# A change to a kernel

A Trainium2 kernel in raw Bass for eight cores. Each change is traced through the code before it is run; then its result is given, and at the end why.

## The inputs

From the reference program:

~~~python
kernel_name = 'mk_seq_preln_d1_jaxref_2048_41bc7e'
def setup_inputs(seed: int = 0):
    np.random.seed(seed)
    _w = jnp.asarray
    def _L0_attn_setup():
        import jax, jax.numpy as jnp
        import numpy as np
        B, S, DIM = (2, 2048, 2048)
        H, HD = (16, 128)
        WIN = 512
        ROPE_BASE = 10000.0
        INIT_STD = 0.02
        def _rope(x, cos, sin):
            x1 = x[..., 0::2]
            x2 = x[..., 1::2]
            c = cos[None, None]
            s = sin[None, None]
            r1 = x1 * c - x2 * s
            r2 = x1 * s + x2 * c
            return jnp.stack([r1, r2], axis=-1).reshape(x.shape)
        key = jax.random.key(seed)
        ks = jax.random.split(key, 5)
        x = jax.random.normal(ks[0], (B, S, DIM), dtype=jnp.float32)
        Wq = jax.random.normal(ks[1], (DIM, DIM), dtype=jnp.float32) * INIT_STD
        Wk = jax.random.normal(ks[2], (DIM, DIM), dtype=jnp.float32) * INIT_STD
        Wv = jax.random.normal(ks[3], (DIM, DIM), dtype=jnp.float32) * INIT_STD
        Wo = jax.random.normal(ks[4], (DIM, DIM), dtype=jnp.float32) * INIT_STD
        return {'x': x, 'Wq': Wq, 'Wk': Wk, 'Wv': Wv, 'Wo': Wo}
    _L0_attn_in = _L0_attn_setup()
    def _L0_ffn_setup():
        import jax, jax.numpy as jnp
        import numpy as np
        key = jax.random.key(seed)
        k1, k2, k3, k4, k5 = jax.random.split(key, 5)
        B, L, H, N = (2, 2048, 2048, 8192)
        x = jax.random.normal(k1, (B, L, H), dtype=jnp.float32)
        W0 = jax.random.normal(k2, (N, H), dtype=jnp.float32) * (1.0 / np.sqrt(H))
        bias0 = jax.random.normal(k3, (N,), dtype=jnp.float32) * 0.02
        W1 = jax.random.normal(k4, (H, N), dtype=jnp.float32) * (1.0 / np.sqrt(N))
        bias1 = jax.random.normal(k5, (H,), dtype=jnp.float32) * 0.02
        return {'x': x, 'W0': W0, 'bias0': bias0, 'W1': W1, 'bias1': bias1}
    _L0_ffn_in = _L0_ffn_setup()
    _d = {
        "L0_attn_x": _L0_attn_in["x"],
        "L0_attn_Wq": _L0_attn_in["Wq"],
        "L0_attn_Wk": _L0_attn_in["Wk"],
        "L0_attn_Wv": _L0_attn_in["Wv"],
        "L0_attn_Wo": _L0_attn_in["Wo"],
        "L0_ffn_W0": _L0_ffn_in["W0"],
        "L0_ffn_bias0": _L0_ffn_in["bias0"],
        "L0_ffn_W1": _L0_ffn_in["W1"],
        "L0_ffn_bias1": _L0_ffn_in["bias1"],
    }
    _x0 = _d["L0_attn_x"]
    _d["L0_attn_x"] = jax.random.normal(jax.random.fold_in(jax.random.key(seed), 1), (2, 8192, 2048), dtype=_x0.dtype)
    del _x0
    return _d
~~~

## The kernel

This version passes the check below. Parts that the changes do not touch are left out, as marked.

~~~python
import numpy as np
import ml_dtypes
from contextlib import ExitStack
import concourse.bass as bass
import concourse.mybir as mybir
from concourse.bass_utils import run_bass_kernel_spmd
F32 = mybir.dt.float32
F16 = mybir.dt.float16
BF16 = mybir.dt.bfloat16
AF = mybir.ActivationFunctionType
OP = mybir.AluOpType
AX = mybir.AxisListType
BF = ml_dtypes.bfloat16
B, S, D, H, HD, WIN = 2, 8192, 2048, 16, 128, 512
TOWN = 2048
CTX = TOWN + WIN
NI = D // 128
NT0 = CTX // 128
DFF = 8192
SCALE = float(HD) ** -0.5
NEGM = -1.0e9
EPS = 1e-5
DMA_SCRATCH = 16384
NPROJ = 224
NWO = 64
NQ = 4 * (NPROJ + NWO)
NSTEP = 256
NGRP = 64
NPAIR = 72
def item(i):
    u, r = divmod(i, 28)
    if r < 4:
        return u, 0, "kkvv"[r], r % 2
    b, r = divmod(r - 4, 6)
    return u, b + 1, "kkqqvv"[r], r % 2
def pair_of(i):
    u, r = divmod(i, 28)
    if r < 4:
        return 9 * u
    b, r = divmod(r - 4, 6)
    return 9 * u + 1 + 2 * b + r // 2
def step(s):
    u, r = divmod(s, 32)
    return u, 1 + r // 8, (r // 4) % 2, r % 4
def table(keys):
    t = {}
    for n, q in keys:
        t.setdefault(q, []).append(n)
    return t
S_KEY = [44 + (7 * s) // 2 + max(0, 16 - s // 4) for s in range(NSTEP)]
T_KEY = [k + 4 for k in S_KEY]
G_KEY = [T_KEY[4 * g + 3] + 5 for g in range(NGRP)]
V_KEY = [k + 3 for k in G_KEY]
PAIR_LAST = [i for i in range(NPROJ) if item(i)[2] != "v" and item(i)[3] == 1]
R_KEY = [4 * i + 10 for i in PAIR_LAST]
NTWO = 12
TR_KEY = ([-20, -15, -10, -5] + [4 * t for t in range(8)]
          + [32, 37, 42, 47, 52, 58, 64, 70])
TR_GAP = [0] * NTWO + [3] * (NT0 - NTWO)
def wq(t):
    return 4 * NPROJ + 16 * t
L2T_ITEM = [max(4 * t + 12, 20 + 2 * t) for t in range(8)]
L2T_KEY = [4 * (NPROJ + w) for w in L2T_ITEM]
T_S = table(enumerate(S_KEY))
T_T = table(enumerate(T_KEY))
T_G = table(enumerate(G_KEY))
T_V = table(enumerate(V_KEY))
T_M = table((s, k + 1) for s, k in enumerate(S_KEY))
T_X = table((s, k + 2) for s, k in enumerate(S_KEY))
T_N = table((s, k + 3) for s, k in enumerate(S_KEY))
T_O = table((g, k + 2) for g, k in enumerate(V_KEY))
T_OST = table((g, k + 3) for g, k in enumerate(V_KEY))
T_EV = table((i, 4 * i + 4) for i in range(NPROJ))
T_SW = table((r, 4 * i + 5) for r, i in enumerate(PAIR_LAST))
T_RM = table(enumerate(R_KEY))
T_RA = table((r, k + 1) for r, k in enumerate(R_KEY))
T_TR = [table((t, k + r * TR_GAP[t]) for t, k in enumerate(TR_KEY))
        for r in range(2)]
T_TE = [table((t, k + (2 if t < NTWO else 1 + 3 * r))
              for t, k in enumerate(TR_KEY)) for r in range(2)]
T_ST = table((t, k - 5) for t, k in enumerate(TR_KEY))
T_NM = table((t, k - 4) for t, k in enumerate(TR_KEY))
T_LN = table((t, k - 3) for t, k in enumerate(TR_KEY))
T_YA = table((w, 4 * (NPROJ + w) + 4) for w in range(NWO))
T_YS = table((w, 4 * (NPROJ + w) + 5) for w in range(NWO))
T_NM2 = table((t, wq(t) + 22) for t in range(16))
T_LN2 = table((t, wq(t) + 23) for t in range(16))
T_YST = table((t, wq(t) + 20) for t in range(16))
T_LST = table((t, wq(t) + 27) for t in range(16))
T_XL = table((t, max(wq(t) - 28, 0 if t == 0 else 4 * NPROJ + 1))
             for t in range(16))
T_LL = table((t, max(wq(t) + 28, L2T_KEY[t] - 12 if t < 2 else
                     L2T_KEY[t - 2] + 4)) for t in range(8))
T_L2T = table(enumerate(L2T_KEY))
T_L2E = table((t, k + 1) for t, k in enumerate(L2T_KEY))
T_TSUM = table([(0, L2T_KEY[7] + 4)])
Q0, Q1 = -26, NQ + 32
F2U = []
for _op in range(2):
    for _v in range(4):
        for _t in range(8):
            _p = 38 * _op + 8 * _v + (_t & ~1)
            if _op == 1 and _v == 0 and _t < 2:
                continue
            F2U.append((_op, _t, _p, 8))
# ... lines 106 to 108 left out
NPOS = 76
F2_FIRST = [min(u for u, (o, t, p, n) in enumerate(F2U) if p <= q < p + n)
            for q in range(NPOS)]
F2_LAST = [max(u for u, (o, t, p, n) in enumerate(F2U) if p <= q < p + n)
           for q in range(NPOS)]
F2_T0 = {(o, t): min(u for u, x in enumerate(F2U) if x[:2] == (o, t))
         for o in range(2) for t in range(8)}
F2_V0 = {(o, t): max(u for u, x in enumerate(F2U)
                     if x[:2] == (o, t) and x[2] - 38 * o < 8)
         for o in range(2) for t in range(8)}
F2_V1 = {(o, t): min(u for u, x in enumerate(F2U)
                     if x[:2] == (o, t) and x[2] - 38 * o >= 8)
         for o in range(2) for t in range(8)}
F2_T1 = {(o, t): max(u for u, x in enumerate(F2U) if x[:2] == (o, t))
         for o in range(2) for t in range(8)}
NW1 = 12
W1S_MID = table([(8, 1), (9, 1)] + [
    (q, F2_FIRST[q] - 2 + (q & 1)) for q in range(10, NPOS)
    if not 38 <= q < 46] + [(38, 30), (39, 30), (40, 31), (41, 31)])
W1S_END = table((q, 33) for q in range(42, 46))
def build_nc():
    nc = bass.Bass("TRN2", target_bir_lowering=False,
                   dynamic_dma_scratch_size=DMA_SCRATCH)
    def dram_in(name, shape, dtype=F32):
        return nc.dram_tensor(name, shape, dtype, kind="ExternalInput").ap()
    def dram_tmp(name, shape, dtype):
        return nc.dram_tensor(name, shape, dtype, kind="Internal").ap()
    x_ctx = dram_in("x_ctx", [CTX, D])
    wqkv = dram_in("wqkv", [8 * 3 * 4 * 128, 1024])
    wo_l = dram_in("wo_l", [4 * 128, 8192])
    w0_l = dram_in("w0_l", [16 * 128, 8192])
    w1_l = dram_in("w1_l", [64 * 128, 2048])
    bias0_t = dram_in("bias0_t", [128, 64])
    bias1_r = dram_in("bias1_r", [1, D])
    cc_in = dram_in("cc", [128, CTX], F16)
    ss_in = dram_in("ss", [128, CTX], F16)
    mrow_in = dram_in("mrow", [1, 128], BF16)
    one_in = dram_in("one", [1, 32], BF16)
    idh_in = dram_in("idh", [128, 128], F16)
    mgt_in = dram_in("mgt", [128, 128], F16)
    mle_in = dram_in("mle", [128, 128], F16)
    pm_in = dram_in("pm", [128, 128], mybir.dt.uint8)
    o_sp = dram_tmp("o_sp", [4 * 128, 16 * 512], F16)
    y_sp = dram_tmp("y_sp", [TOWN, D], F32)
    l2_sp = dram_tmp("l2_sp", [TOWN, D], F16)
    g_sp = dram_tmp("g_sp", [8 * 128, 32 * 896], F16)
    out = nc.dram_tensor("out", [TOWN, D], F32, kind="ExternalOutput").ap()
    FB = (nc.sbuf_base + 31) // 32 * 32
    def at(name, shape, dt, off):
        return nc.alloc_sbuf_tensor_at(name, shape, dt, offset=FB + off)
    ln1T = [at(f"ln1T{b}", [128, 8192], F16, 16384 * b) for b in range(5)]
    wb = [[at(f"wb{j}{k}", [128, 4096], F16, 81920 + 24576 * j + 8192 * n)
           for n, k in enumerate("kvq")] for j in range(2)]
    xb = [at(f"xb{j}", [128, D], F32, 106496 + 8192 * j) for j in range(3)]
    kr = [at(f"kr{b}", [128, 1024], F16, 131072 + 2048 * b) for b in range(5)]
    vr = [at(f"vr{b}", [128, 1024], F16, 141312 + 2048 * b) for b in range(5)]
    qr = [at(f"qr{b}", [128, 1024], F16, 151552 + 2048 * b) for b in range(4)]
    ccs = at("ccs", [128, CTX], F16, 159744)
    sss = at("sss", [128, CTX], F16, 164864)
    pb = [at(f"pb{j}", [128, 512], F16, 169984 + 1024 * j) for j in range(4)]
    pt = [at(f"pt{j}", [128, 2048], F16, 174080 + 4096 * j) for j in range(2)]
    ptb = [at(f"ptb{j}", [128, 512], F16, 182272 + 1024 * j) for j in range(2)]
    ost = [at(f"ost{j}", [128, 512], F16, 184320 + 1024 * j) for j in range(4)]
    eb = [at(f"er{j}", [128, 1024], F16, 190464 + 2048 * j) for j in range(3)]
    es = [at(f"es{j}", [128, 1024], F16, 196608 + 2048 * j) for j in range(3)]
    lnb = [at(f"lnb{j}", [128, D], F16, 202752 + 4096 * j) for j in range(2)]
    wo = [at(f"wo{c}", [128, 8192], F16, 16384 * c) for c in range(4)]
    oT = [at("oT0", [128, 8192], F16, 81920), at("oT1", [128, 8192], F16, 114688)]
    yb = [at(f"yb{j}", [128, D], F32, o) for j, o in
          enumerate((98304, 106496, 65536, 73728))]
    xop = [at("xop0", [128, 7 * 4096], F16, 131072),
           at("xop1", [128, 7 * 4096], F16, 0)]
    w0r = [at(f"w0r{j}", [128, 16 * 512], F16, 81920 + 16384 * j)
           for j in range(3)]
    w0s = [at("w0s0", [128, 3 * 1024], F16, 196608),
           at("w0s1", [128, 3 * 1024], F16, 57344)]
    ts1 = at("ts1", [128, 512], F32, 63488)
    tac = at("tac", [128, 512], F32, 65536)
    tcc = at("tcc", [128, 512], F32, 67584)
    gst = [at("gst0", [128, 4 * 896], F16, 69632),
           at("gst1", [128, 4 * 896], F16, 202752)]
    l2b = [at(f"l2b{j}", [128, D], F16, 188416 + j * 4096) for j in range(2)]
    b1t = at("b1t", [128, D], F32, 73728)
    aq = [at("aq0", [128, 8 * 896], F16, 114688),
          at("aq1", [128, 8 * 896], F16, 81920)]
    w1s = [at(f"w1s{j}", [128, 7 * 512], F16, o) for j, o in enumerate(
        [131072 + 7168 * j for j in range(8)] + [96256, 103424, 196608, 203776])]
    ebuf = [at(f"eb{j}", [128, 2048], F32, 8192 * (j - 1) if j else 188416)
            for j in range(8)]
    qa = [at(f"qa{j}", [128, 512], F32, 57344 + 2048 * j) for j in range(8)]
    idh = at("idh_s", [128, 128], F16, 210944)
    mgt = at("mgt_s", [128, 128], F16, 211200)
    mle = at("mle_s", [128, 128], F16, 211456)
    pm = at("pm_s", [128, 128], mybir.dt.uint8, 211712)
    mrow = at("mrow_s", [1, 128], BF16, 211840)
    one = at("one_s", [1, 32], BF16, 212096)
    bias0_s = at("bias0_s", [128, 64], F32, 212160)
    stats = at("stats", [128, 48], F32, 212416)
    sm = at("sm", [128, 28], F32, 212608)
    aggr, rstd, nmr = sm[:, 0:4], sm[:, 4:6], sm[:, 6:8]
    rstdl, nmean, eps_t = sm[:, 8:10], sm[:, 10:12], sm[:, 12:13]
    sums, nmax, rec = sm[:, 16:20], sm[:, 20:24], sm[:, 24:28]
    ctx = ExitStack()
    with ctx:
        pk = ctx.enter_context(nc.psum_tensor("pk", [128, 3072], F32))
        ptr = [ctx.enter_context(nc.psum_tensor(f"ptr{j}", [128, 1024], F16))
               for j in range(2)]
        fs = {n: ctx.enter_context(nc.semaphore(n)) for n in (
            "sCst", "sRec", "sEps", "sTab", "sMsk", "sBn", "sAg", "sRs", "sNm", "sLn", "sTr",
            "sTe0", "sTe1", "sItem", "sEv", "sRm", "sRope", "sS", "sPc",
            "sMax", "sExp", "sNorm", "sG", "sPV", "sO", "sYe",
            "sL2T", "sXeD", "sXeA", "sXt", "sB0", "sW0S", "sF1P", "sF1E",
            "sF1A", "sGsum", "sGst0", "sGst1", "sA0", "sA1", "sW1S", "sF2P",
            "sF2E", "sB1L", "sYb", "sFin")}
        def sems(name, n):
            return [ctx.enter_context(nc.semaphore(f"{name}{j}"))
                    for j in range(n)]
        sPT = sems("sPT", 4)
        sX, sXp = sems("sX", 3), sems("sXp", 3)
        sWK, sWV, sWQ = sems("sWK", 2), sems("sWV", 2), sems("sWQ", 2)
        sSw, sOst, sOT, sWo = sems("sSw", 3), sems("sOst", 4), sems("sOT", 2), sems("sWo", 4)
        sXw, sYs, sLs, sLL = sems("sXw", 4), sems("sYs", 4), sems("sLs", 2), sems("sLL", 2)
        sW0L, sW1L = sems("sW0L", 3), sems("sW1L", NW1)
        sY, sOut = sems("sY", 8), sems("sOut", 8)
        def sc_bank(s):
            return pk[:, (s % 2) * 512:(s % 2) * 512 + 512]
        def dg_part(s):
            return pk[:, 1024 + (s % 4) * 128:1024 + (s % 4) * 128 + 128]
        def pj_bank(i):
            c = (3, 5)[i % 2] * 512
            return pk[:, c:c + 512]
        pv_bank = pk[:, 2048:2560]
        def tr_bank(t, r):
            return ptr[1 if r == 1 and t < NTWO else 0]
        def pe_transpose(tn, t, r):
            if r == 0:
                tn.wait_ge(fs["sLn"], t + 1)
                if t == 0:
                    tn.wait_ge(fs["sCst"], 16)
            if t < NTWO:
                if t >= 1:
                    tn.wait_ge(fs["sTe1" if r else "sTe0"], t)
            elif r == 1:
                tn.wait_ge(fs["sTe0"], t + 1)
            else:
                tn.wait_ge(fs["sTe0"], t)
                tn.wait_ge(fs["sTe1"], t)
            ins = None
            for j in range(8):
                ins = tn.transpose(
                    tr_bank(t, r)[:, j * 128:(j + 1) * 128],
                    lnb[t % 2][:, (8 * r + j) * 128:(8 * r + j + 1) * 128],
                    idh[:])
            ins.then_inc(fs["sTr"], 1)
        def pe_proj(tn, i, q):
            u, b, kind, half = item(i)
            w = wb[u % 2]["kvq".index(kind)]
            if q == 0:
                if i >= 2:
                    tn.wait_ge(fs["sEv"], i - 1)
                if half == 0 and b <= 1:
                    ws = {"k": sWK, "v": sWV, "q": sWQ}[kind]
                    if (b == 0) == (kind != "q"):
                        tn.wait_ge(ws[u % 2], 64 * (u // 2 + 1))
# ... lines 273 to 275 left out
            bank = pj_bank(i)
            ins = None
            if kind == "v":
                tt, k0 = divmod(q, 2)
# ... lines 280 to 294 left out
        def pe_wo(tn, w, q):
# ... lines 296 to 306 left out
            bank = pj_bank(NPROJ + w)
            ins = None
            for h in range(4 * q, 4 * q + 4):
                o = h * 512 + (t % 4) * 128
                ins = tn.matmul(bank, oT[b % 2][:, o:o + 128],
                                wo[c][:, h * 512:(h + 1) * 512],
                                start=(h == 0), stop=(h == 15))
            if q == 3:
                ins.then_inc(fs["sItem"], 1)
        def pe_scores(tn, s):
            u, b, h, qc = step(s)
            r = 9 * u + 2 * b
            if s % 8 == 0:
                tn.wait_ge(fs["sRope"], r + 1)
            if s == 0:
                tn.wait_ge(fs["sMsk"], 5 * 16)
            if s >= 2:
                tn.wait_ge(fs["sExp"], s - 1)
            bank = sc_bank(s)
            q = qr[b - 1][:, h * 512 + qc * 128:h * 512 + (qc + 1) * 128]
            n1 = 512 - 128 * qc
            k0, k1 = h * 512 + qc * 128, h * 512
            if b == 1:
                tn.matmul(bank[:, 0:n1], mrow[:, :],
                          one[:, :].unsqueeze(1).broadcast_to([1, n1 // 32, 32]),
                          start=True, stop=False)
            tn.matmul(bank[:, 0:n1], q, kr[b - 1][:, k0:k0 + n1],
                      start=(b > 1), stop=True)
            if qc > 0:
                tn.matmul(bank[:, n1:512], q, kr[b][:, k1:k1 + 128 * qc],
                          start=True, stop=True)
            if s >= 1:
                tn.wait_ge(fs["sPc"], s)
            tn.matmul(dg_part(s), q, kr[b][:, k0:k0 + 128],
                      start=True, stop=True).then_inc(fs["sS"], 1)
        def pe_pv(tn, g):
            u, b, h, _ = step(4 * g)
            tn.wait_ge(fs["sG"], 2 * g + 2)
            if g >= 1:
                tn.wait_ge(fs["sO"], g)
            if h == 0:
                tn.wait_ge(fs["sEv"], 28 * u + 6 * b + 4)
            ins = None
            for qc in range(4):
                for j in range(5):
                    kt = qc + j
                    v = vr[b - 1 + kt // 4]
                    c = (kt % 4) * 256 + h * 128
                    if j < 4:
                        p = pt[g % 2][:, qc * 512 + j * 128:
                                      qc * 512 + (j + 1) * 128]
                    else:
                        p = ptb[g % 2][:, qc * 128:(qc + 1) * 128]
                    ins = tn.matmul(pv_bank[:, qc * 128:(qc + 1) * 128],
                                    v[:, c:c + 128], p,
                                    start=(j == 0), stop=(j == 4))
            ins.then_inc(fs["sPV"], 1)
        def act_rstd(sc, n):
            j = n % 2
            sc.wait_ge(fs["sNm"], n + 1)
            sc.activation(rstdl[:, j:j + 1], aggr[:, 2 * j + 1:2 * j + 2],
                          AF.Ln, bias=eps_t).then_inc(fs["sRs"], 1)
            sc.wait_ge(fs["sRs"], 3 * n + 1)
            sc.activation(rstd[:, j:j + 1], rstdl[:, j:j + 1], AF.Exp,
                          scale=-0.5).then_inc(fs["sRs"], 1)
            sc.wait_ge(fs["sRs"], 3 * n + 2)
            sc.activation(nmr[:, j:j + 1], nmean[:, j:j + 1], AF.Identity,
                          scale=rstd[:, j:j + 1]).then_inc(fs["sRs"], 1)
            sc.wait_ge(fs["sRs"], 3 * n + 3)
        def act_norm(sc, t):
            act_rstd(sc, t)
            if t >= 2:
                sc.wait_ge(fs["sTr"], 2 * t - 2)
            sc.activation(lnb[t % 2][:], xb[t % 3][:], AF.Identity,
                          scale=rstd[:, t % 2:t % 2 + 1],
                          bias=nmr[:, t % 2:t % 2 + 1]).then_inc(fs["sLn"], 1)
        def ln1_dst(t, r):
            b, j = divmod(t, 4)
            return ln1T[b][:, :].rearrange("p (k c) -> p k c", k=16)[
                :, 8 * r:8 * r + 8, j * 128:(j + 1) * 128]
        def act_tevac(sc, t):
            sc.wait_ge(fs["sTr"], 2 * t + 2)
            sc.copy(ln1_dst(t, 1), tr_bank(t, 1)[:, :].rearrange(
                "p (k c) -> p k c", k=8)).then_inc(fs["sTe1"], 1)
        def act_item(sc, i):
            u, b, kind, half = item(i)
            sc.wait_ge(fs["sItem"], i + 1)
            if kind == "v":
                if u >= 1:
                    sc.wait_ge(fs["sPV"], 8 * (u - 1) + min(2 * b + 2, 8))
                dst = vr[b][:, half * 512:(half + 1) * 512]
                sc.copy(dst, pj_bank(i)).then_inc(fs["sEv"], 1)
            else:
                r = pair_of(i)
                if r >= 3:
                    sc.wait_ge(fs["sRope"], r - 2)
                dst = eb[r % 3][:, half * 512:(half + 1) * 512]
                sc.activation(dst, pj_bank(i), AF.Copy,
                              scale=SCALE if kind == "q" else 1.0
                              ).then_inc(fs["sEv"], 1)
        def act_exp(sc, s):
            sc.wait_ge(fs["sMax"], s + 1)
            if s >= 4:
                sc.wait_ge(sPT[s % 4], 16 * (s // 4))
            j = s % 4
            sc.activation(pb[j][:], sc_bank(s), AF.Exp,
                          bias=nmax[:, j:j + 1], accum_out=sums[:, j:j + 1]
                          ).then_inc(fs["sExp"], 1)
        def act_out(sc, g):
            sc.wait_ge(fs["sPV"], g + 1)
            if g >= 4:
                sc.wait_ge(sOst[g % 4], 16 * (g // 4))
            sc.copy(ost[g % 4][:], pv_bank).then_inc(fs["sO"], 1)
        def act_norm2(sc, t):
            act_rstd(sc, NT0 + t)
            if t >= 2:
                sc.wait_ge(sLs[t % 2], 16 * (t // 2))
            sc.activation(lnb[t % 2][:], yb[t % 4][:], AF.Identity,
                          scale=rstd[:, t % 2:t % 2 + 1],
                          bias=nmr[:, t % 2:t % 2 + 1]).then_inc(fs["sLn"], 1)
        def dve_stats(v, n, k, src):
            if k == 0 and n >= 2:
                v.wait_ge(fs["sLn"], n - 1)
            c = (n % 2) * 24 + k * 6
            v.bn_stats(stats[:, c:c + 6], src).then_inc(fs["sBn"], 1)
        def dve_chain(v, n):
            j = n % 2
            v.wait_ge(fs["sBn"], 4 * n + 4)
            v.bn_aggr(aggr[:, 2 * j:2 * j + 2], stats[:, 24 * j:24 * j + 24]
                      ).then_inc(fs["sAg"], 1)
            v.wait_ge(fs["sAg"], n + 1)
            v.tensor_scalar(nmean[:, j:j + 1], aggr[:, 2 * j:2 * j + 1],
                            -1.0, None, OP.mult).then_inc(fs["sNm"], 1)
        def dve_tevac(v, t):
            v.wait_ge(fs["sTr"], 2 * t + 1)
            v.tensor_copy(ln1_dst(t, 0), ptr[0][:, :].rearrange(
                "p (k c) -> p k c", k=8)).then_inc(fs["sTe0"], 1)
        def rope_cols(r):
            u, n = divmod(r, 9)
            b = (n + 1) // 2
            return u, b, n > 0 and n % 2 == 0
        def dve_rope_mul(v, r):
            u, b, isq = rope_cols(r)
            v.wait_ge(sSw[r % 3], 32 * (r // 3 + 1))
            if r == 0:
                v.wait_ge(fs["sTab"], 32)
            e = eb[r % 3][:, :].rearrange("p (h c) -> p h c", h=2)
            w = es[r % 3][:, :].rearrange("p (h c) -> p h c", h=2)
            cb = ccs[:, b * 512:(b + 1) * 512].unsqueeze(1).broadcast_to(
                [128, 2, 512])
            sb = sss[:, b * 512:(b + 1) * 512].unsqueeze(1).broadcast_to(
                [128, 2, 512])
            v.tensor_tensor(w, w, sb, OP.mult).then_inc(fs["sRm"], 1)
            v.tensor_tensor(e, e, cb, OP.mult).then_inc(fs["sRm"], 1)
        def dve_rope_add(v, r):
            u, b, isq = rope_cols(r)
            v.wait_ge(fs["sRm"], 2 * r + 2)
            if u >= 1:
                n = 8 * b if isq else min(8 * b + 8, 32)
                v.wait_ge(fs["sS"], 32 * (u - 1) + n)
            dst = qr[b - 1] if isq else kr[b]
            v.tensor_tensor(dst[:], eb[r % 3][:], es[r % 3][:], OP.add
                            ).then_inc(fs["sRope"], 1)
        def dve_merge(v, s):
            v.wait_ge(fs["sS"], s + 1)
            bank = sc_bank(s)
            v.copy_predicated(bank[:, 0:128], pm[:], dg_part(s)
                              ).then_inc(fs["sPc"], 1)
        def dve_max(v, s):
            v.wait_ge(fs["sPc"], s + 1)
            v.tensor_reduce(nmax[:, s % 4:s % 4 + 1], sc_bank(s), AX.X, OP.max,
                            negate=True).then_inc(fs["sMax"], 1)
        def dve_pnorm(v, s):
            j = s % 4
            v.wait_ge(fs["sExp"], s + 1)
            v.reciprocal(rec[:, j:j + 1], sums[:, j:j + 1]
                         ).then_inc(fs["sRec"], 1)
            v.wait_ge(fs["sRec"], s + 1)
            v.tensor_scalar(pb[j][:], pb[j][:], rec[:, j:j + 1], None,
                            OP.mult).then_inc(fs["sNorm"], 1)
        def dve_tri(v, g):
            for qc in range(4):
                v.wait_ge(sPT[qc], 16 * (g + 1))
            src = pt[g % 2][:, :].rearrange("p (q c) -> p q c", q=4)[:, :, 0:128]
            dst = ptb[g % 2][:, :].rearrange("p (q c) -> p q c", q=4)
            le = mle[:, :].unsqueeze(1).broadcast_to([128, 4, 128])
            gt = mgt[:, :].unsqueeze(1).broadcast_to([128, 4, 128])
            v.tensor_tensor(dst, src, le, OP.mult).then_inc(fs["sG"], 1)
            v.wait_ge(fs["sG"], 2 * g + 1)
            v.tensor_tensor(src, src, gt, OP.mult).then_inc(fs["sG"], 1)
        def dve_yadd(v, w):
            t, c = divmod(w, 4)
            v.wait_ge(fs["sItem"], NPROJ + w + 1)
            if c == 0:
                v.wait_ge(sXw[t % 4], 16 * (t // 4 + 1))
            y = yb[t % 4][:, c * 512:(c + 1) * 512]
            v.tensor_tensor(y, y, pj_bank(NPROJ + w), OP.add
                            ).then_inc(fs["sYe"], 1)
        def dve_ystat(v, w):
            t, c = divmod(w, 4)
            v.wait_ge(fs["sYe"], w + 1)
            dve_stats(v, NT0 + t, c, yb[t % 4][:, c * 512:(c + 1) * 512])
        def sp_swap(s, r):
            s.wait_ge(fs["sEv"], PAIR_LAST[r] + 1)
            s.dma_start(es[r % 3][0:64, :], eb[r % 3][64:128, :]
                        ).then_inc(sSw[r % 3], 16)
            s.dma_start(es[r % 3][64:128, :], eb[r % 3][0:64, :]
                        ).then_inc(sSw[r % 3], 16)
        def sp_ptrans(sp, s):
            g, qc = divmod(s, 4)
            sp.wait_ge(fs["sNorm"], s + 1)
            if qc == 0 and g >= 2:
                sp.wait_ge(fs["sPV"], g - 1)
            sp.dma_start_transpose(
                pt[g % 2][:, qc * 512:(qc + 1) * 512].rearrange(
                    "p (j c) -> p j c", j=4),
                pb[s % 4][:]).then_inc(sPT[qc], 16)
        def sp_ostore(s, g):
            u, b, h, _ = step(4 * g)
            s.wait_ge(fs["sO"], g + 1)
            c = (2 * u + h) * 512
            s.dma_start(o_sp[(b - 1) * 128:b * 128, c:c + 512], ost[g % 4][:]
                        ).then_inc(sOst[g % 4], 16)
        def pool_oload(s, b, part):
            g = (48 if part == 0 else 56) + 2 * (b - 1)
            for gg in (g, g + 1):
                s.wait_ge(sOst[gg % 4], 16 * (gg // 4 + 1))
            if part == 0:
                s.wait_ge(fs["sItem"], (196, 224, 240, 256)[b - 1])
            c0, c1 = (0, 14 * 512) if part == 0 else (14 * 512, 8192)
            s.dma_start(oT[(b - 1) % 2][:, c0:c1],
                        o_sp[(b - 1) * 128:b * 128, c0:c1]
                        ).then_inc(sOT[(b - 1) % 2], 16)
        def sp_xload(s, t):
            if t < 4:
                s.wait_ge(fs["sItem"], 196 if t == 0 else 224)
            else:
                s.wait_ge(sYs[t % 4], 16 * (t // 4))
                s.wait_ge(fs["sLn"], NT0 + t - 3)
            s.dma_start(yb[t % 4][:],
                        x_ctx[WIN + t * 128:WIN + (t + 1) * 128, :]
                        ).then_inc(sXw[t % 4], 16)
        def sp_ystore(s, t):
            s.wait_ge(fs["sYe"], 4 * t + 4)
            s.dma_start(y_sp[t * 128:(t + 1) * 128, :], yb[t % 4][:]
                        ).then_inc(sYs[t % 4], 16)
        def sp_l2store(s, t):
            s.wait_ge(fs["sLn"], NT0 + t + 1)
            s.dma_start(l2_sp[t * 128:(t + 1) * 128, :], lnb[t % 2][:]
                        ).then_inc(sLs[t % 2], 16)
        def load_l2(s, t):
            s.wait_ge(sLs[t % 2], 16 * (t // 2 + 1))
            if t < 2:
                s.wait_ge(fs["sRope"], NPAIR)
            else:
                s.wait_ge(fs["sL2T"], 2 * (t - 1))
            s.dma_start(l2b[t % 2][:], l2_sp[t * 128:(t + 1) * 128, :]
                        ).then_inc(sLL[t % 2], 16)
        def bank(u, which):
            c = ((u % 2) * 3 + "XYZ".index(which)) * 512
            return pk[:, c:c + 512]
        def xblk(tp, blk):
            return xop[tp][:, blk * 4096:(blk + 1) * 4096]
        B11, B12, B21, B22, T1, T2, T4 = range(7)
        T3 = B12
        def w0raw(u, kh, nh):
            g = u // 2
            return w0r[g % 3][:, :].rearrange(
                "p (k n) -> p k n", n=512)[
                :, kh * 8:(kh + 1) * 8,
                (u % 2) * 256 + nh * 128:(u % 2) * 256 + (nh + 1) * 128]
        def w0sum(u, i):
            return w0s[u % 2][:, i * 1024:(i + 1) * 1024].rearrange(
                "p (k n) -> p k n", n=128)
        def gblk(u, blk):
            return gst[u % 2][:, :].rearrange(
                "p (i b c) -> p i b c", b=7, c=128)[:, :, blk, :]
        A11, A12, A21, A22, S1, S2, S4 = range(7)
        S3 = A21
        def w1blk(pos, blk, n=1):
            return w1s[pos % NW1][:, blk * 512:(blk + n) * 512]
        def eacc(t8, i, n=1):
            return ebuf[t8][:, i * 512:(i + n) * 512]
        C11, C12, C21, C22 = range(4)
        gv = g_sp.rearrange("(t p) (m c) -> t p m c", p=128, c=896)
        yv = y_sp.rearrange("(g h i p) o -> g i p h o", g=2, h=2, i=4)
        ov = out.rearrange("(g h i p) o -> g i p h o", g=2, h=2, i=4)
        def a_parts(u):
            return 1 if F2U[u][2] % 38 + F2U[u][3] <= 32 else 2
        def load_a(s, u):
            op, t8, p0, nk = F2U[u]
            st = (p0 - 38 * op) % 32
            sm = fs["sA0" if u % 2 == 0 else "sA1"]
            dst = aq[u % 2][:, :].rearrange("p (m c) -> p m c", c=896)
            n1 = min(nk, 32 - st)
            s.dma_start(dst[:, 0:n1, :],
                        gv[t8, :, st:st + n1, :]).then_inc(sm, 16)
            if n1 < nk:
                s.dma_start(dst[:, n1:nk, :],
                            gv[t8, :, 0:nk - n1, :]).then_inc(sm, 16)
        def a_count(u):
            return 16 * sum(a_parts(w) for w in range(u % 2, u + 1, 2))
        def load_y(s, op, t8):
            s.dma_start(
                ebuf[t8][:, 0:2048].rearrange("p (h o) -> p h o", h=2),
                yv[t8 // 4, t8 % 4, :, :, op * 1024:(op + 1) * 1024]
            ).then_inc(sY[t8], 16)
        def store_o(s, op, t8):
            s.wait_ge(fs["sFin"], 3 * (8 * op + t8 + 1))
            s.dma_start(
                ov[t8 // 4, t8 % 4, :, :, op * 1024:(op + 1) * 1024],
                ebuf[t8][:, 0:2048].rearrange("p (h o) -> p h o", h=2)
            ).then_inc(sOut[t8], 16)
        def load_w1(g, pos):
            op, k = divmod(pos, 38)
            m = op * 32 + k % 32
            g.dma_start(w1blk(pos, 0, 4), w1_l[m * 128:(m + 1) * 128, :]
                        ).then_inc(sW1L[pos % NW1], 16)
        def load_w0(g, gi, kq):
            n = gi % 16
            g.dma_start(w0r[gi % 3][:, kq * 4096:(kq + 1) * 4096],
                        w0_l[n * 128:(n + 1) * 128, kq * 4096:(kq + 1) * 4096]
                        ).then_inc(sW0L[gi % 3], 16)
        def y_bias(g, op, t8):
            g.wait_ge(fs["sF2E"], 7 * (F2_V0[op, t8] + 1))
            y = ebuf[t8][:, 0:2048].rearrange("p (h o) -> p h o", h=2)
            g.tensor_tensor(
                y, y, b1t[:, op * 1024:(op + 1) * 1024].unsqueeze(1
                                                ).broadcast_to([128, 2, 1024]),
                OP.add).then_inc(fs["sYb"], 1)
        def l2_transpose(tn, t):
            tn.wait_ge(sLL[t % 2], 16 * (t // 2 + 1))
            for r in range(2):
                if t >= 1:
                    tn.wait_ge(fs["sXeD" if r == 0 else "sXeA"], t)
                ins = None
                for jj in range(8):
                    ic = 8 * r + jj
# ... lines 645 to 649 left out
        def f1_prod(tn, u, which, first, lhs, rhs_blk, last):
            tp = u // 32
            ins = None
            for k in range(8):
                ins = tn.matmul(
                    bank(u, which), lhs[:, k, :],
                    xblk(tp, rhs_blk)[:, k * 512:(k + 1) * 512],
                    start=(first and k == 0), stop=(k == 7),
                    skip_group_check=not first)
            ins.then_inc(fs["sF1P"], 1)
        def f1_unit(tn, u):
# ... lines 661 to 665 left out
            if u == 1:
                tn.wait_ge(fs["sYe"], NWO)
                tn.wait_ge(fs["sO"], NGRP)
            if u == 32:
                tn.wait_ge(fs["sXt"], 8)
# ... lines 671 to 686 left out
        def f2_prod(tn, u, which, first, ablk, bblk, last):
            op, t8, p0, nk = F2U[u]
            ins = None
            for k in range(nk):
                c = k * 896 + ablk * 128
                ins = tn.matmul(
                    bank(u, which), aq[u % 2][:, c:c + 128],
                    w1blk(p0 + k, bblk),
                    start=(first and k == 0), stop=(k == nk - 1),
                    skip_group_check=not first)
            ins.then_inc(fs["sF2P"], 1)
        def f2_unit(tn, u):
# ... lines 699 to 719 left out
            f2_prod(tn, u, "Y", False, S4, B22, True)
        def f1_gelu(sc, u, blk_, src, n):
            sc.activation(gblk(u, blk_),
                          src.rearrange("p (i c) -> p i c", c=128),
                          AF.Gelu, bias=bias0_s[:, n:n + 1]
                          ).then_inc(fs["sF1A"], 1)
        def x_evac_a(sc, t):
            sc.wait_ge(fs["sL2T"], 2 * t + 2)
            sc.copy(x_dst(t, 1), ptr[1][:, :].rearrange(
                "p (k c) -> p k c", k=8)).then_inc(fs["sXeA"], 1)
        def x_dst(t, r):
            tp, tt = divmod(t, 8)
            b = (B11, B12, B21, B22)[2 * r + tt // 4]
            c = (tt % 4) * 128
            return xblk(tp, b).rearrange(
                "p (k s) -> p k s", k=8)[:, :, c:c + 128]
# ... lines 736 to 767 left out
        def x_evac_v(v, t):
            v.wait_ge(fs["sL2T"], 2 * t + 1)
            v.tensor_copy(x_dst(t, 0), ptr[0][:, :].rearrange(
                "p (k c) -> p k c", k=8)).then_inc(fs["sXeD"], 1)
# ... lines 772 to 802 left out
        def f2_evac(v, u):
# ... lines 804 to 815 left out
            else:
                if u == F2_V1[op, t8]:
                    v.wait_ge(fs["sYb"], 8 * op + t8 + 1)
                v.tensor_add(q, q, bank(u, "X")).then_inc(fs["sF2E"], 1)
            for i, (pe, acc, bk) in enumerate((
                    (2, C21, "Y"), (3, C22, "Z"), (4, C11, "X"),
                    (5, C22, "Y"), (6, C21, "Z"), (7, C12, "Y"))):
# ... lines 823 to 837 left out
        with nc.Block() as blk:
            @blk.sync
            def _(s):
# ... lines 841 to 869 left out
                for u in range(NU1):
# ... lines 871 to 881 left out
                    ).then_inc(fs["sGst0" if u % 2 == 0 else "sGst1"], 16)
                    if u >= 60 and u < 62:
                        s.wait_ge(fs["sGst0"], 16 * 28)
                        s.wait_ge(fs["sGst1"], 16 * 28)
# ... lines 886 to 896 left out
            def _(g):
                def load_w(u, k, sm):
                    for kg in range(4):
                        n = ((u * 3 + "kvq".index(k)) * 4 + kg) * 128
                        g.dma_start(
                            wb[u % 2]["kvq".index(k)][
                                :, kg * 1024:(kg + 1) * 1024],
                            wqkv[n:n + 128, :]).then_inc(sm[u % 2], 16)
                def load_x(t):
                    g.wait_ge(fs["sLn"], t - 2)
                    g.dma_start(xb[t % 3][:], x_ctx[t * 128:(t + 1) * 128, :]
                                ).then_inc(sXp[t % 3], 16)
                load_w(0, "k", sWK)
                load_w(0, "v", sWV)
                for t in range(3, NT0):
                    load_x(t)
                    if t == 5:
                        load_w(0, "q", sWQ)
                g.wait_ge(fs["sLn"], NT0)
                for u in range(1, 8):
                    if u >= 2:
# ... lines 918 to 933 left out
                load_w0(g, 0, 1)
                g.wait_ge(fs["sLn"], NT0 + 13)
                g.wait_ge(sYs[0], 64)
                load_w0(g, 1, 0)
                g.wait_ge(fs["sLn"], NT0 + 14)
                g.wait_ge(sYs[1], 64)
                load_w0(g, 1, 1)
# ... lines 941 to 991 left out
            def _(sc):
                sc.wait_ge(fs["sEps"], 1)
                for q in range(Q0, Q1):
# ... lines 995 to 1006 left out
                    for t in T_L2E.get(q, ()):
                        if t == 0:
                            sc.wait_ge(fs["sRope"], NPAIR)
                            sc.wait_ge(fs["sPV"], NGRP)
                        x_evac_a(sc, t)
                sc.wait_ge(fs["sB0"], 16)
                for u in range(NU1):
# ... lines 1014 to 1023 left out
                    if u == 1:
                        sc.wait_ge(sLs[0], 16 * 8)
                        sc.wait_ge(sLs[1], 16 * 8)
                    if u >= 2:
                        sc.wait_ge(fs["sGst0" if u % 2 == 0 else "sGst1"],
# ... lines 1029 to 1045 left out
                for u in range(NU2):
# ... lines 1047 to 1049 left out
                    for op in range(2):
                        for t8 in range(8):
                            if u == F2_T1[op, t8]:
                                store_o(sc, op, t8)
                            if op == 0 and u == F2_T1[op, t8] + 1:
                                sc.wait_ge(sOut[t8], 16)
                                load_y(sc, 1, t8)
            @blk.vector
            def _(v):
                v.memset(eps_t, EPS).then_inc(fs["sEps"], 1)
                for q in range(Q0, Q1):
# ... lines 1061 to 1086 left out
                    for t in T_NM2.get(q, ()):
                        dve_chain(v, NT0 + t)
                    for t in T_L2E.get(q, ()):
                        if t == 0:
                            v.wait_ge(fs["sPV"], NGRP)
                        x_evac_v(v, t)
                    if q in T_TSUM:
# ... lines 1094 to 1099 left out
                v.wait_ge(fs["sItem"], NPROJ + NWO)
                v.wait_ge(fs["sLn"], NT0 + 15)
                v.wait_ge(sYs[2], 64)
                for u in range(NU1):
# ... lines 1104 to 1125 left out
                    v.tensor_add(tac[:], tac[:], bank(u, "Z")
                                 ).then_inc(fs["sF1E"], 1)
                    if u >= 48 and u % 2 == 0:
                        f2_wsum(v, (u - 48) // 2)
                    v.wait_ge(fs["sF1P"], 7 * u + 7)
# ... lines 1131 to 1136 left out
def _host_prep(inputs):
# ... lines 1138 to 1149 left out
    def unit_cols(wt):
        return wt.reshape(4, 4, 128, 8, 256).transpose(3, 0, 2, 1, 4).reshape(
            8, 4, 128, 1024)
# ... lines 1153 to 1165 left out
    idh = np.eye(128, dtype=np.float16)
    rr, cc_ = np.arange(128)[:, None], np.arange(128)[None, :]
    mgt = (rr > cc_).astype(np.float16)
    mle = (rr <= cc_).astype(np.float16)
    pm = (cc_ <= rr).astype(np.uint8)
    one = np.ones((1, 32), dtype=BF)
    def per_core_inputs(core):
# ... lines 1173 to 1182 left out
        inv = (1.0 / (10000.0 ** (np.arange(0, HD, 2, dtype=np.float32) / HD))
               ).astype(np.float32)
        fr = pos[None, :] * inv[:, None]
        c64 = np.cos(fr).astype(np.float32)
        s64 = np.sin(fr).astype(np.float32)
# ... lines 1188 to 1195 left out
def kernel(**inputs):
    in_maps = _host_prep(inputs)
    nc = build_nc()
    res = run_bass_kernel_spmd(nc, in_maps, core_ids=list(range(8)))
    x = np.asarray(inputs["L0_attn_x"])
    full = np.empty((B, S, D), dtype=np.float32)
    for c in range(8):
        b, q = c // 4, c % 4
        full[b, q * TOWN:(q + 1) * TOWN, :] = res.results[c]["out"]
    return full
~~~

## The check

Each version is built for the chip and then run in the instruction-level simulator with its race detector on. The run must end, and the outputs must be finite and agree with the reference within bounds. A version can fail by a data race, a semaphore race, a deadlock, NaN or inf, wrong values, a read of memory that it has not written, or a refusal by the build. The simulator fills memory that was never written with NaN and refuses most reads of bytes that still belong to an earlier tile.

## Change 1, to the kernel above

~~~diff
--- before.py
+++ after.py
@@ -49,7 +49,7 @@
     return t
 S_KEY = [44 + (7 * s) // 2 + max(0, 16 - s // 4) for s in range(NSTEP)]
 T_KEY = [k + 4 for k in S_KEY]
-G_KEY = [T_KEY[4 * g + 3] + 5 for g in range(NGRP)]
+G_KEY = [T_KEY[4 * g + 3] + 16 for g in range(NGRP)]
 V_KEY = [k + 3 for k in G_KEY]
 PAIR_LAST = [i for i in range(NPROJ) if item(i)[2] != "v" and item(i)[3] == 1]
 R_KEY = [4 * i + 10 for i in PAIR_LAST]
@@ -165,13 +165,16 @@
     qr = [at(f"qr{b}", [128, 1024], F16, 151552 + 2048 * b) for b in range(4)]
     ccs = at("ccs", [128, CTX], F16, 159744)
     sss = at("sss", [128, CTX], F16, 164864)
-    pb = [at(f"pb{j}", [128, 512], F16, 169984 + 1024 * j) for j in range(4)]
-    pt = [at(f"pt{j}", [128, 2048], F16, 174080 + 4096 * j) for j in range(2)]
+    pb = [at(f"pb{j}", [128, 512], F16, o) for j, o in enumerate(
+        (169984, 171008, 172032, 173056, 208896, 209920))]
+    pt = [at(f"pt{j}", [128, 2048], F16, o)
+          for j, o in enumerate((174080, 178176, 204800))]
     ptb = [at(f"ptb{j}", [128, 512], F16, 182272 + 1024 * j) for j in range(2)]
     ost = [at(f"ost{j}", [128, 512], F16, 184320 + 1024 * j) for j in range(4)]
     eb = [at(f"er{j}", [128, 1024], F16, 190464 + 2048 * j) for j in range(3)]
     es = [at(f"es{j}", [128, 1024], F16, 196608 + 2048 * j) for j in range(3)]
     lnb = [at(f"lnb{j}", [128, D], F16, 202752 + 4096 * j) for j in range(2)]
+    lna = [at(f"lna{j}", [128, D], F16, 196608 + 4096 * j) for j in range(2)]
     wo = [at(f"wo{c}", [128, 8192], F16, 16384 * c) for c in range(4)]
     oT = [at("oT0", [128, 8192], F16, 81920), at("oT1", [128, 8192], F16, 114688)]
     yb = [at(f"yb{j}", [128, D], F32, o) for j, o in
@@ -223,7 +226,7 @@
         def sems(name, n):
             return [ctx.enter_context(nc.semaphore(f"{name}{j}"))
                     for j in range(n)]
-        sPT = sems("sPT", 4)
+        sPT = sems("sPT", 6)
         sX, sXp = sems("sX", 3), sems("sXp", 3)
         sWK, sWV, sWQ = sems("sWK", 2), sems("sWV", 2), sems("sWQ", 2)
         sSw, sOst, sOT, sWo = sems("sSw", 3), sems("sOst", 4), sems("sOT", 2), sems("sWo", 4)
@@ -353,7 +356,7 @@
                     v = vr[b - 1 + kt // 4]
                     c = (kt % 4) * 256 + h * 128
                     if j < 4:
-                        p = pt[g % 2][:, qc * 512 + j * 128:
+                        p = pt[g % 3][:, qc * 512 + j * 128:
                                       qc * 512 + (j + 1) * 128]
                     else:
                         p = ptb[g % 2][:, qc * 128:(qc + 1) * 128]
@@ -406,10 +409,12 @@
                               ).then_inc(fs["sEv"], 1)
         def act_exp(sc, s):
             sc.wait_ge(fs["sMax"], s + 1)
-            if s >= 4:
-                sc.wait_ge(sPT[s % 4], 16 * (s // 4))
+            if s == 4:
+                sc.wait_ge(fs["sTr"], 2 * NT0)
+            if s >= 6:
+                sc.wait_ge(sPT[s % 6], 16 * (s // 6))
             j = s % 4
-            sc.activation(pb[j][:], sc_bank(s), AF.Exp,
+            sc.activation(pb[s % 6][:], sc_bank(s), AF.Exp,
                           bias=nmax[:, j:j + 1], accum_out=sums[:, j:j + 1]
                           ).then_inc(fs["sExp"], 1)
         def act_out(sc, g):
@@ -417,11 +422,18 @@
             if g >= 4:
                 sc.wait_ge(sOst[g % 4], 16 * (g // 4))
             sc.copy(ost[g % 4][:], pv_bank).then_inc(fs["sO"], 1)
+        def l2_src(t):
+            return (lna if t < 4 else lnb)[t % 2]
         def act_norm2(sc, t):
             act_rstd(sc, NT0 + t)
             if t >= 2:
                 sc.wait_ge(sLs[t % 2], 16 * (t // 2))
-            sc.activation(lnb[t % 2][:], yb[t % 4][:], AF.Identity,
+            if t == 0:
+                sc.wait_ge(fs["sRope"], NPAIR)
+            if t == 4:
+                sc.wait_ge(fs["sPV"], NGRP)
+                sc.wait_ge(sLs[1], 32)
+            sc.activation(l2_src(t)[:], yb[t % 4][:], AF.Identity,
                           scale=rstd[:, t % 2:t % 2 + 1],
                           bias=nmr[:, t % 2:t % 2 + 1]).then_inc(fs["sLn"], 1)
         def dve_stats(v, n, k, src):
@@ -482,12 +494,13 @@
             v.reciprocal(rec[:, j:j + 1], sums[:, j:j + 1]
                          ).then_inc(fs["sRec"], 1)
             v.wait_ge(fs["sRec"], s + 1)
-            v.tensor_scalar(pb[j][:], pb[j][:], rec[:, j:j + 1], None,
+            v.tensor_scalar(pb[s % 6][:], pb[s % 6][:], rec[:, j:j + 1], None,
                             OP.mult).then_inc(fs["sNorm"], 1)
         def dve_tri(v, g):
             for qc in range(4):
-                v.wait_ge(sPT[qc], 16 * (g + 1))
-            src = pt[g % 2][:, :].rearrange("p (q c) -> p q c", q=4)[:, :, 0:128]
+                s = 4 * g + qc
+                v.wait_ge(sPT[s % 6], 16 * (s // 6 + 1))
+            src = pt[g % 3][:, :].rearrange("p (q c) -> p q c", q=4)[:, :, 0:128]
             dst = ptb[g % 2][:, :].rearrange("p (q c) -> p q c", q=4)
             le = mle[:, :].unsqueeze(1).broadcast_to([128, 4, 128])
             gt = mgt[:, :].unsqueeze(1).broadcast_to([128, 4, 128])
@@ -515,12 +528,14 @@
         def sp_ptrans(sp, s):
             g, qc = divmod(s, 4)
             sp.wait_ge(fs["sNorm"], s + 1)
-            if qc == 0 and g >= 2:
-                sp.wait_ge(fs["sPV"], g - 1)
+            if s == 8:
+                sp.wait_ge(fs["sTr"], 2 * NT0)
+            if qc == 0 and g >= 3:
+                sp.wait_ge(fs["sPV"], g - 2)
             sp.dma_start_transpose(
-                pt[g % 2][:, qc * 512:(qc + 1) * 512].rearrange(
+                pt[g % 3][:, qc * 512:(qc + 1) * 512].rearrange(
                     "p (j c) -> p j c", j=4),
-                pb[s % 4][:]).then_inc(sPT[qc], 16)
+                pb[s % 6][:]).then_inc(sPT[s % 6], 16)
         def sp_ostore(s, g):
             u, b, h, _ = step(4 * g)
             s.wait_ge(fs["sO"], g + 1)
@@ -552,7 +567,7 @@
                         ).then_inc(sYs[t % 4], 16)
         def sp_l2store(s, t):
             s.wait_ge(fs["sLn"], NT0 + t + 1)
-            s.dma_start(l2_sp[t * 128:(t + 1) * 128, :], lnb[t % 2][:]
+            s.dma_start(l2_sp[t * 128:(t + 1) * 128, :], l2_src(t)[:]
                         ).then_inc(sLs[t % 2], 16)
         def load_l2(s, t):
             s.wait_ge(sLs[t % 2], 16 * (t // 2 + 1))
~~~

### Trace

1. Hunks, in order.
   - `G_KEY` goes from +5 to +16 and `V_KEY` follows, so tri, PV, out and ostore come 11 ticks later.
   - `pb` has 6 slots, with pb4 at 208896 and pb5 at 209920. `pt` has 3, with pt2 at 204800..208896. `lna0` is at 196608 and `lna1` at 200704, ending at 204800.
   - `sPT` has 6 semaphores.
   - PV reads `pt[g % 3]`; `ptb[g % 2]` stays.
   - `act_exp` waits on `sPT[s % 6]`, and on sTr at s == 4. nmax and sums stay at `s % 4`.
   - `l2_src` gives lna for t < 4, and `act_norm2` gains waits at t = 0 and t = 4.
   - pnorm, tri, ptrans and l2store are reindexed, and ptrans waits for `sPV` g-2 from g = 3.

2. Bytes. lnb0 is 202752..206848 and lnb1 is 206848..210944. So pt2 covers the tail of lnb0 and the head of lnb1, and pb4 and pb5 fill the end of lnb1 up to 210944, where idh starts. lna0 covers es0 and es1. lna1 covers es2 (200704..202752) and the first 2048 bytes of lnb0. lna and pt2 meet at 204800 without overlap. Nothing grows past the old top.

3. Does pb4 or pt2 hit an lnb still in LN1 use? exp(4) waits `sTr` 2*NT0 = 40. Each of the 20 tiles adds 2, so 40 means that every transpose has read lnb. exp(5) follows on ACT. pt2 is first written by ptrans(8), which has the same wait, and s = 9..11 are issued after it. Can the wait hang? S_KEY[4] = 44+14+15 = 73, so exp(4) is at 75. The last LN1 transpose is at 70+3 = 73 and its ACT evacuation is at 74, ahead of exp(4). Everything it needs comes earlier, so it ends.

4. pb ring and sPT. exp(6) waits sPT[0] ≥ 16, which is transpose 0. exp(255) (255 = 6*42+3) waits sPT[3] ≥ 672, the 42nd increment, which belongs to s = 249. Transpose s follows sNorm s+1, hence exp(s), hence the full landing of s-6. Each semaphore therefore has one DMA in flight, as the Trainium skill's DMA page asks when it warns about sharing. tri(g) waits `16 * (s // 6 + 1)` for its own four steps: g = 1 has s = 4, 5 at 16 and s = 6, 7 at 32 on sPT[0] and sPT[1]. These counts are right. All transposes stay on SP, one stream.

5. pt ring. Group 3 writes pt0 after sPV ≥ 1, so PV 0 has finished; group 63 waits 61, which is PV 60. tri's in-place write comes before PV through sG. Closed.

6. Is ptb still protected? tri(g) writes `ptb[g % 2]`, last read by PV(g-2). Before the change the transposes of g waited for sPV g-1; now they prove only PV(g-3). The direct chain is gone, so another is needed.
   - DVE's merge(s) waits `sS` s+1, raised by a score matmul. If that step stands on PE after PV(g-2), and merge(s) stands on DVE before tri(g), the order holds. The Trainium skill's TensorE page says that matmuls start and complete in program order.
   - g = 2: V_KEY[0] = S_KEY[3]+23 = 70+23 = 93. S_KEY[11] = 44+38+14 = 96, merge at 97, tri(2) at 116. Holds.
   - g = 32: S_KEY[131] = 44+458 = 502, tri at 522. V_KEY[30] = S_KEY[123]+23 = 474+23 = 497. Step 131 at 502 is after it and its merge at 503 is before 522. Holds.
   - g = 62: tri at S_KEY[251]+20 = 942; V_KEY[60] = S_KEY[243]+23 = 917. Step 255 at 936, merge at 937. Holds.
   - g = 63: tri at 956; V_KEY[61] = S_KEY[247]+23 = 908+23 = 931. Step 255 at 936 is still later, by 5 ticks, and merge(255) comes before 956. Holds even with no further scores.

7. Four-slot statistics under six-slot pb. exp(s) rewrites sums[s % 4], which reciprocal(s-4) reads. exp(s) waits sMax s+1, and max(s) stands on DVE at least 12 ticks after pnorm(s-4), which had itself waited on `sRec`. So the read is over. nmax[j]: pnorm(s-4) waited for sExp s-3 before max(s) is issued. rec[j]: reciprocal(s) and tensor_scalar(s-4) share the DVE; the Trainium skill's VectorE page says that the next op starts once the pipe empties. That covers a write after a read, and merge and its sPc wait lie between as well.

8. Late PV against V items: does ACT's wait cycle? Item v of unit 1, b = 0 (i = 30) is at key 124 and needs sPV 2: V_KEY[1] = S_KEY[7]+23 = 83+23 = 106. b = 1 is at 148 and needs PV 3 at 132; b = 2 at 172 and PV 5 at 158; b = 3 at 196 and PV 7 at 184. Unit 2, b = 0 is at 236 against PV 9 at 210. All producers come earlier. Transpose 4g at S_KEY[4g]+4 needs PV(g-3), about 9 ticks earlier.

9. Late PV against the Wo phase. The oT load for block 1 needs groups 56 and 57 stored: V_KEY[57] = 852+23 = 875, ostore 878, before the first Wo item at 896. Block 2 needs group 59, at 903, before 960. The body of pe_wo is partly left out, but it keeps these inputs. PV 63 is at 959 and act_out at 961; x_evac's `sPV` NGRP wait is at 977. No cycle shows.

10. lna lifetime. norm2(0) at 919 waits sRope 72; the last rope add is at 894+1 = 895, after which es has no reader. norm2(1) follows on ACT; its extra 2048 bytes of lnb0 were freed by the sTr wait at exp(4). t = 2 and 3 wait for `sLs` 16. t = 4 at 983 waits sPV 64, so pt2 and all pb transposes are consumed, plus sLs[0] ≥ 32 and `sLs[1]` ≥ 32, so lna1 has left for DRAM before lnb0's head is overwritten. l2store(3) is at 971, before 983. Store and norm both use `l2_src`. w0s0 at 196608 lies over lna, but `dve_stats` of NT0+15 waits `sLn` NT0+14 on the vector engine first, behind norm2(12) and norm2(13) and their `sLs` waits; f1_wsum is left out.

11. Weighing. The riskiest access is tri's write of ptb, whose direct guard vanished. `v.wait_ge(fs["sS"], s + 1)` in an intervening merge closes it, down to g = 63 by 5 ticks. The aliases of lnb and es are held by the added waits, the counts agree, and no wait points forward. The forecast is a pass, the remaining doubt lying in left-out lines.

Verdict before the run: it passes the check (chance of passing: 85 in 100).

### Result

The version passed the check. It also gave the right result on a Trainium2 chip.

## Why change 1 passed

A near version failed with a data race:

~~~text
RaceCondition: Single-core race (core 0)
WRITE(lnb0_94) without proper synchronization with prior op READ(lna1_97) that updates sLs1 to 32, but this WRITE only waited on sLs1 >= 16. The prior op is SDMA packets on HWDGE queue of SP (qSPDynamicHW) engines 0,1,2,3,4,5,6,7,8,9,10,11,12,13,14,15 (#491 on engine 0).
Prior Instruction I-1130 :  SP DMACopy out=[dt.float16@l2_sp_set+786432:[[2048, 128], [1, 2048]]] in=[dt.float16@lna1_97_set:[[2048, 128], [1, 2048]]] queue=qSPDynamicHW mode=Copy oob_is_err=True cce_op=AluOpType.bypass single_packet=False ant_dge_precooked=True  update:S[sLs1]+=16
[cut]
~~~

From that version to this one:

~~~diff
--- before.py
+++ after.py
@@ -433,4 +433,5 @@
             if t == 4:
                 sc.wait_ge(fs["sPV"], NGRP)
+                sc.wait_ge(sLs[1], 32)
             sc.activation(l2_src(t)[:], yb[t % 4][:], AF.Identity,
                           scale=rstd[:, t % 2:t % 2 + 1],
~~~

The tightest alias is `lna1` against `lnb0`. `lna1` covers 200704 to 204800 and `lnb0` covers 202752 to 206848, so they share 2048 bytes. `act_norm2` at t = 3 fills `lna1`, SP stores it to `l2_sp`, and `act_norm2` at t = 4 writes `lnb0`.

At t = 4 the line `sc.wait_ge(sLs[t % 2], 16 * (t // 2))` watches only `sLs[0]`. The earlier t = 3 wait asks `sLs[1]` for only 16, the store of t = 1. The added `sc.wait_ge(sLs[1], 32)` demands the store of t = 3 as well.

The near version lacks that line. Its message names a WRITE of `lnb0_94` that "only waited on sLs1 >= 16", against the READ of `lna1_97` that raises `sLs1` to 32. The DRAM offset 786432 is 3 × 128 × 2048, so the read is the store of t = 3. The WRITE's instruction is cut; likely it is the t = 4 activation.

The rule comes from the code's byte ranges and the message, and the Trainium skill agrees: a DMA's data is settled only at its full completion count.

The other new aliases with `lnb` and `es` are closed by `sc.wait_ge(fs["sTr"], 2 * NT0)`, `sc.wait_ge(fs["sRope"], NPAIR)` and `sc.wait_ge(fs["sPV"], NGRP)`.

The trace in hindsight. The forecast was right. Step 10 decided it, quoting both 32 counts and the head of `lnb0`; step 11 nevertheless ranked `ptb` as riskiest.

Step 7, "the next op starts once the pipe empties": the Trainium skill excepts an op that is not held. `rec` rests on exp(s) waiting `sMax` s+1, with merge(s) and its `sPc` wait after tensor_scalar(s-4) on DVE.

Step 7, "at least 12 ticks": where `dve_max` is called is left out. If it stands at the merge's key, the early gap is 11 (s = 4: 74 against 63); the order holds either way.

Step 8, "about 9 ticks earlier": 10 in the early groups (g = 3: 103 against 93), 13 later (g = 30: 468 against 455).

Steps 6, 8 and 9 read order within the loops from the key tables, whose bodies are partly left out. The result settles, for the simulator's detector, the `ptb` and `rec` doubts; the chip gave a right result.

To carry over. When a ring of buffers switches to another base that overlaps it at a shifted address, list the byte overlaps and check that the first write waits for the store of every overlapped slot, not only that of its own parity.
